# A change to a kernel

A Trainium2 kernel in Tile for eight cores. Each change is traced through the code before it is run; then its result is given, and at the end why.

## The inputs

From the reference program:

~~~python
kernel_name = 'mk_hybrid_d1_jaxref_r8_749510'
~~~

The reference program's inputs, by name, type and shape, before any split over the cores:

~~~text
L0_attn_a_h: bfloat16 [8, 512, 128]
L0_attn_a_Wl: bfloat16 [128, 128]
L0_attn_a_Wr: bfloat16 [128, 128]
L0_attn_a_att_l: bfloat16 [1, 16]
L0_attn_a_att_r: bfloat16 [1, 16]
L0_attn_a_Wf: bfloat16 [128, 128]
L0_attn_a_ln_gamma: bfloat16 [128]
L0_attn_a_ln_beta: bfloat16 [128]
L0_attn_b_Wq: bfloat16 [128, 128]
L0_attn_b_Wk: bfloat16 [128, 128]
L0_attn_b_Wv: bfloat16 [128, 128]
L0_attn_b_Wo: bfloat16 [128, 128]
L0_attn_b_bo: bfloat16 [128]
L0_ffn_router_w: bfloat16 [8, 128]
L0_ffn_w1: bfloat16 [8, 128, 512]
L0_ffn_w2: bfloat16 [8, 512, 128]
~~~

## The kernel

This version passes the check below.

~~~python
import numpy as np
import concourse.bass as bass
from concourse import mybir
F32 = mybir.dt.float32
BF16 = mybir.dt.bfloat16
U32 = mybir.dt.uint32
I32 = mybir.dt.int32
ACT = mybir.ActivationFunctionType
ALU = mybir.AluOpType
AX = mybir.AxisListType
P = 128
EPS = 1e-5
SHIFT, LO, TINY, BIG = 50.0, 1e-30, 1e-37, 1e30
BOUND = ((SHIFT + 81.0) / (128.0 * 8.0 ** -0.5)) ** 8
def input_shard_spec():
    return {"L0_attn_a_h": (("core_a", "core_b", "hbm"), None, None)}
def _consts():
    import ml_dtypes
    bf = ml_dtypes.bfloat16
    p = np.arange(P)
    ident = np.eye(P)
    upper = (p[:, None] < p[None, :]).astype(np.float32)
    incl = upper + ident
    ones = np.ones((P, P))
    block = (p[:, None] // 16 == p[None, :] // 16).astype(np.float32)
    rep16 = (p[:, None] == p[None, :] % 16).astype(np.float32)
    diag = (p[:, None] <= p[None, :]).astype(np.float32)
    off = (p[:, None] > p[None, :]).astype(np.float32)
    sel = (((p[:, None] // 8) % 4) == np.arange(4)[None, :]).astype(np.float32)
    thr = np.broadcast_to(1024.0 * np.arange(9)[None, :], (P, 9))
    iota = np.broadcast_to(np.arange(8.0)[None, :], (P, 8))
    a1 = np.concatenate([ident, block, ones, rep16], 1).astype(bf)
    head = (p[:, None] // 8 == p[None, :] // 8).astype(np.float32)
    a2 = np.concatenate([head, upper, incl, diag, off, -30000.0 * (1 - diag), -30000.0 * (1 - off)], 1).astype(bf)
    f = np.concatenate([sel, thr, iota, np.full((P, 1), EPS), np.ones((P, 1)), ident], 1).astype(np.float32)
    dim = 8
    inv = 1.0 / 10000.0 ** (np.arange(0, dim, 2, dtype=np.float32) / dim)
    fr = np.arange(512, dtype=np.float32)[:, None] * inv[None, :].astype(np.float32)
    emb = np.concatenate([fr, fr], -1)
    cos, sin = np.cos(emb).T, np.sin(emb).T
    sgn = np.where(np.arange(8) < 4, -1.0, 1.0)[:, None]
    cosT = np.tile(cos, (16, 1))
    sinT = np.tile(sin * sgn, (16, 1))
    sc = 8.0 ** -0.5
    cs = np.concatenate([cosT * sc, sinT * sc, cosT, sinT], 1).astype(bf)
    r, e = np.arange(64) // 8, np.arange(64) % 8
    base = np.stack([(e[:, None] < np.arange(8)) | ((e[:, None] == np.arange(8)) & (r[:, None] < k)) for k in range(8)])
    return a1, a2, f, cs, base.astype(np.float32)
def kernel(tc, ins, outs):
    nc = tc.nc
    out = outs[0]
    x_d = ins["L0_attn_a_h"]
    consts = _consts()
    a1_d, a2_d, f_d, cs_d, base_d = (nc.inline_tensor(v, name=f"c_{i}") for i, v in enumerate(consts))
    with (
        tc.sbuf_pool(name="cst", bufs=1) as cst,
        tc.sbuf_pool(name="wk", bufs=2) as wk,
        tc.sbuf_pool(name="hp", bufs=10) as hp,
        tc.psum_pool(name="pb", bufs=2) as pb,
        tc.psum_pool(name="py", bufs=2) as py,
        tc.psum_pool(name="ps", bufs=2) as ps,
    ):
        uid = [0]
        def nm(s):
            uid[0] += 1
            return f"{s}_{uid[0]}"
        def C(shape, dt, name):
            return cst.tile(shape, dt, name=nm(name))
        def B(shape, dt, name):
            return pb.tile(shape, dt, name=nm(name), tag="b")
        def Y(shape, dt, name):
            return py.tile(shape, dt, name=nm(name), tag="y")
        def S(shape, dt, name):
            return ps.tile(shape, dt, name=nm(name), tag="s")
        def load(eng, shape, src, name, dt=BF16):
            t = C(shape, dt, name)
            eng.dma_start(out=t[:], in_=src)
            return t
        nc.scalar.preload_act_table_set("natural_log_exp_and_others")
        x_sb = C([P, 4, P], BF16, "x_sb")
        nc.sync.dma_start(out=x_sb[:].rearrange("p (a b) d -> p a b d", b=2), in_=x_d[0].rearrange("(a p b) d -> p a b d", a=2, b=2))
        wr_raw = load(nc.scalar, [P, P], ins["L0_attn_a_Wr"][:, :], "wr_raw")
        ca = load(nc.sync, [P, 4 * P], a1_d[:, :], "ca")
        ident, block, ones, rep16 = (ca[:, i * P:(i + 1) * P] for i in range(4))
        att16 = load(nc.scalar, [16, 1], ins["L0_attn_a_att_r"][:, :].rearrange("o d -> d o"), "att16")
        wf_raw = load(nc.sync, [P, P], ins["L0_attn_a_Wf"][:, :], "wf_raw")
        cf = load(nc.sync, [P, consts[2].shape[1]], f_d[:, :], "cf", F32)
        sel4, thr, iota, one1 = cf[:, 0:4], cf[:, 4:13], cf[:, 13:21], cf[:, 22:23]
        identf = cf[:, 23:23 + P]
        epsc = C([P, 1], F32, "epsc")
        nc.vector.memset(epsc[:], EPS)
        rw_raw = load(nc.sync, [8, P], ins["L0_ffn_router_w"][:, :], "rw_raw")
        gam = load(nc.sync, [P, P], ins["L0_attn_a_ln_gamma"][:].unsqueeze(0).to_broadcast([P, P]), "gam")
        bet = load(nc.sync, [P, P], ins["L0_attn_a_ln_beta"][:].unsqueeze(0).to_broadcast([P, P]), "bet")
        wq_raw, wk_raw, wv_raw, wo_raw = (load(nc.sync, [P, P], ins["L0_attn_b_" + k][:, :], k) for k in ("Wq", "Wk", "Wv", "Wo"))
        ca2 = load(nc.sync, [P, 7 * P], a2_d[:, :], "ca2")
        w1 = C([P, 8, 512], BF16, "w1")
        w2 = C([P, 8, 4, P], BF16, "w2")
        for n, c in enumerate((0, 4)):
            nc.sync.dma_start(out=w1[:, c:c + 4], in_=ins["L0_ffn_w1"][c:c + 4].rearrange("e d f -> d e f"))
            nc.sync.dma_start(out=w2[:, c:c + 4], in_=ins["L0_ffn_w2"][c:c + 4].rearrange("e (p j) d -> p e j d", j=4))
        head, upper, incl = (ca2[:, i * P:(i + 1) * P] for i in range(3))
        masks, bars = ca2[:, 3 * P:5 * P], ca2[:, 5 * P:7 * P]
        cs = load(nc.sync, [P, 4, 512], cs_d[:, :].rearrange("p (a t) -> p a t", a=4), "cs")
        bo = load(nc.gpsimd, [P, P], ins["L0_attn_b_bo"][:].unsqueeze(0).to_broadcast([P, P]), "bo")
        pid = nc.gpsimd.partition_id()
        before = load(nc.gpsimd, [64, 8], base_d[bass.ds(pid, 1), :, :].rearrange("o p e -> (o p) e"), "before", F32)
        def H(t, a):
            return t[:, 2 * a:2 * a + 2]
        def stats(src, a0, n, mv, by_act=False):
            st = wk.tile([P, 4, 6], F32, name=nm("st"), tag="st")
            for t in range(n):
                nc.vector.bn_stats(st[:, t, :], src[:, a0 + t, :])
            for t in range(n):
                nc.vector.bn_aggr(mv[:, a0 + t, :], st[:, t, :])
            v = mv[:, a0:a0 + n, 1]
            if by_act:
                ln = wk.tile([P, n], F32, name=nm("ln"), tag="ln")
                nc.scalar.activation(ln[:], v, ACT.Ln, bias=epsc[:])
                return nc.scalar.activation(v, ln[:], ACT.Exp, scale=-0.5)
            w = wk.tile([P, n], F32, name=nm("nw_w"), tag="nw_w")
            a = wk.tile([P, n], F32, name=nm("nw_a"), tag="nw_a")
            r = wk.tile([P, n], F32, name=nm("nw_r"), tag="nw_r")
            nc.vector.tensor_scalar(w[:], v, EPS, -0.5, op0=ALU.add, op1=ALU.mult)
            nc.vector.tensor_scalar(r[:].bitcast(I32), w[:].bitcast(I32), -0.5, float(0x5F3759DF - 2**22 - 2**30), op0=ALU.mult, op1=ALU.add)
            for it in range(2):
                for t in range(n):
                    c = slice(t, t + 1)
                    nc.vector.scalar_tensor_tensor(a[:, c], r[:, c], r[:, c], w[:, c], op0=ALU.mult, op1=ALU.mult)
                for t in range(n):
                    c = slice(t, t + 1)
                    nc.vector.scalar_tensor_tensor(v[:, c] if it else r[:, c], a[:, c], 1.5, r[:, c], op0=ALU.add, op1=ALU.mult)
        def normalize(dst, src, mv, a0, n):
            for t in range(a0, a0 + n):
                last = nc.vector.tensor_scalar(dst[:, t, :], src[:, t, :], mv[:, t, 0:1], mv[:, t, 1:2], op0=ALU.subtract, op1=ALU.mult)
            return last
        def transposed(src, name):
            pt = S([P, P], BF16, "pt")
            nc.tensor.transpose(pt[:], src[:], ident)
            w = C([P, P], BF16, name)
            nc.scalar.copy(w[:], pt[:])
            return w
        mv0 = C([P, 4, 2], F32, "mv0")
        stats(x_sb, 0, 4, mv0, by_act=True)
        hn = C([P, 4, P], BF16, "hn")
        normalize(hn, x_sb, mv0, 0, 4)
        WrT = transposed(wr_raw, "WrT")
        attp = S([P, 1], F32, "attp")
        nc.tensor.matmul(attp[:], rep16[0:16, :], att16[:], start=True, stop=True)
        attf = C([P, 1], F32, "attf")
        nc.scalar.copy(attf[:], attp[:])
        Afull = C([P, P], BF16, "Afull")
        nc.scalar.activation(Afull[:], block, ACT.Copy, scale=attf[:, 0:1])
        gp = S([P, P], F32, "gp")
        nc.tensor.matmul(gp[:], wr_raw[:], Afull[:], start=True, stop=True)
        G01 = C([P, P], BF16, "G01")
        nc.scalar.activation(G01[:], gp[:], ACT.Copy, scale=0.01)
        WfT = transposed(wf_raw, "WfT")
        pt = Y([P, 512], BF16, "ptT")
        for t in range(4):
            nc.tensor.transpose(pt[:, t * P:(t + 1) * P], hn[:, t, :], ident)
        hnT = C([P, 512], BF16, "hnT")
        nc.vector.tensor_copy(hnT[:], pt[:])
        frT = Y([P, 512], F32, "frT")
        nc.tensor.matmul(frT[:], WrT[:], hnT[:], start=True, stop=True)
        lk = C([P, 512], BF16, "lk")
        nc.scalar.activation(lk[:], frT[:], ACT.Relu, scale=0.99)
        srT = S([P, 512], F32, "srT")
        nc.tensor.matmul(srT[:], G01[:], hnT[:], start=True, stop=False)
        scored = nc.tensor.matmul(srT[:], Afull[:], lk[:], start=False, stop=True)
        nmax = C([P, 1], F32, "nmax")
        nc.vector.tensor_reduce(nmax[:], srT[:], axis=AX.X, op=ALU.max, negate=True)
        pa = C([P, 512], F32, "pa")
        la = C([P, 1], F32, "la")
        nc.scalar.activation(pa[:], srT[:], ACT.Exp, bias=nmax[:], accum_out=la[:])
        scr = C([P, 512], F32, "scr")
        ctx = C([P, 1], F32, "ctx")
        nc.vector.scalar_tensor_tensor(scr[:], pa[:], 1.0, frT[:], op0=ALU.mult, op1=ALU.mult, accum_out=ctx[:])
        rl = C([P, 1], F32, "rl")
        nc.vector.reciprocal(rl[:], la[:])
        c32 = C([P, 1], F32, "c32")
        chi, clo = C([P, 1], BF16, "chi"), C([P, 1], BF16, "clo")
        nc.vector.tensor_scalar(c32[:], ctx[:], rl[:, 0:1], None, op0=ALU.mult)
        nc.vector.tensor_scalar(chi[:], ctx[:], rl[:, 0:1], None, op0=ALU.mult)
        nc.vector.tensor_tensor(clo[:], c32[:], chi[:], op=ALU.subtract)
        okp = C([P, 1], F32, "okp")
        def rotated(w):
            r = C([P, P], BF16, "rot")
            wv, rv = (t[:].rearrange("p (h u i) -> p h u i", u=2, i=4) for t in (w, r))
            nc.gpsimd.tensor_copy(rv[:, :, 0, :], wv[:, :, 1, :])
            nc.gpsimd.tensor_copy(rv[:, :, 1, :], wv[:, :, 0, :])
            return r
        ws = {}
        g, G = C([P, 2, P], F32, "g"), C([P, 2, P], BF16, "G")
        f = C([P, 2], F32, "f")
        def b_weights():
            for k, raw in (("q", wq_raw), ("ku", wk_raw), ("v", wv_raw), ("o", wo_raw)):
                ws[k] = transposed(raw, "w" + k)
            ws["qr"] = rotated(ws["q"])
            gp = S([P, 2, P], F32, "gp")
            for n, k in enumerate(("q", "ku")):
                nc.tensor.matmul(gp[:, n, :], ws[k][:], ws[k][:], start=True, stop=True)
            nc.scalar.copy(g[:], gp[:])
            nc.gpsimd.tensor_scalar(G[:], g[:], 1e4, -1e4, op0=ALU.min, op1=ALU.max)
            nc.gpsimd.tensor_tensor(G[:], G[:], head.unsqueeze(1).to_broadcast([P, 2, P]), op=ALU.mult)
        def b_norms():
            g2p = S([P, 2, P], F32, "g2p")
            for n in range(2):
                nc.tensor.matmul(g2p[:, n, :], G[:, n, :], G[:, n, :], start=True, stop=True)
            for n in range(2):
                nc.scalar.activation(g[:, n, :], g2p[:, n, :], ACT.Square, accum_out=f[:, n:n + 1])
        def b_bound():
            fb = C([P, 2], BF16, "fb")
            nc.gpsimd.tensor_copy(fb[:], f[:])
            fh_ = S([P, 2], F32, "fhead")
            nc.tensor.matmul(fh_[:], head, fb[:], start=True, stop=True)
            nc.scalar.copy(f[:], fh_[:])
            nc.gpsimd.tensor_scalar(okp[:], f[:, 0:1], f[:, 1:2], BOUND, op0=ALU.mult, op1=ALU.is_le)
        def b_key_weights():
            wk_ok = C([P, P], BF16, "wk_ok")
            nc.gpsimd.tensor_scalar(wk_ok[:], wk_raw[:], okp[:, 0:1], None, op0=ALU.mult)
            ws["k"] = transposed(wk_ok, "wk")
            ws["kr"] = rotated(ws["k"])
        with tc.issue_after(scored.ins):
            b_weights()
        fh = Y([P, P], F32, "fh")
        nc.tensor.matmul(fh[:], chi[:].to_broadcast([P, P]), WfT[:], start=True, stop=False)
        nc.tensor.matmul(fh[:], clo[:].to_broadcast([P, P]), WfT[:], start=False, stop=True)
        xb = C([P, 4, P], F32, "xb")
        nc.gpsimd.tensor_tensor(xb[:], x_sb[:], bet[:].unsqueeze(1).to_broadcast([P, 4, P]), op=ALU.add)
        y = C([P, 4, P], F32, "y")
        z = C([P, 4, P], F32, "z")
        x1 = C([P, 4, P], F32, "x1")
        mv1 = C([P, 4, 2], F32, "mv1")
        def attn_a_y(a):
            for t in (2 * a, 2 * a + 1):
                nc.vector.scalar_tensor_tensor(y[:, t, :], x_sb[:, t, :], mv0[:, t, 1:2], fh[:], op0=ALU.mult, op1=ALU.add)
        def attn_a_tail(a, by_act):
            stats(y, 2 * a, 2, mv1, by_act)
            for t in (2 * a, 2 * a + 1):
                nc.vector.scalar_tensor_tensor(z[:, t, :], y[:, t, :], mv1[:, t, 0:1], gam[:], op0=ALU.subtract, op1=ALU.mult)
            for t in (2 * a, 2 * a + 1):
                nc.vector.scalar_tensor_tensor(x1[:, t, :], z[:, t, :], mv1[:, t, 1:2], xb[:, t, :], op0=ALU.mult, op1=ALU.add)
        rsum = C([8, 1], F32, "rsum")
        rwc = C([8, P], F32, "rwc")
        rwT = C([P, 8], F32, "rwT")
        def router_weights():
            nc.vector.tensor_reduce(rsum[:], rw_raw[:], axis=AX.X, op=ALU.add)
            nc.vector.tensor_scalar(rsum[:], rsum[:], 1.0 / P, None, op0=ALU.mult)
            nc.vector.tensor_scalar(rwc[:], rw_raw[:], rsum[:, 0:1], None, op0=ALU.subtract)
            ptr = S([P, 8], F32, "ptr")
            nc.tensor.transpose(ptr[:], rwc[:], identf[0:8, 0:8])
            nc.vector.tensor_copy(rwT[:], ptr[:])
        def warm(n, after):
            w = B([P, 4, 256], F32, "warm")
            with tc.issue_after(after.ins):
                for i in range(n):
                    nc.tensor.matmul(w[:, i % 4, :], ident, ca[:, 0:256], start=True, stop=True)
        class Moe:
            def __init__(self, x_in, dst):
                self.x_in, self.dst = x_in, dst
                self.mv = C([P, 4, 2], F32, "mv")
                self.xn = C([P, 4, P], BF16, "xn")
                self.xTf = C([P, 4, P], F32, "xTf")
                self.xnT = C([P, 4, P], BF16, "xnT")
                self.top = C([P, 4, 8], F32, "top")
                self.idx = C([P, 4, 8], U32, "idx")
                self.mk = C([P, 4, 2, 8], BF16, "mk")
                self.M = C([P, 4, 8], BF16, "M")
                self.ybf = C([P, 2, 8, 2, P], BF16, "ybf")
                self.D = C([P, 4, 8, P], BF16, "D")
                self.cw = C([P, 4, 8], F32, "cw")
                self.cwb = C([P, 4, 8], BF16, "cwb")
                self.sum = C([P, 4, P], F32, "sum")
            def prep(self, a, by_act=False, fill=False):
                pf = S([P, 2, P], F32, "pf")
                for b in range(2):
                    t_ = nc.tensor.transpose(pf[:, b, :], self.x_in[:, 2 * a + b, :], identf)
                self.rstd = stats(self.x_in, 2 * a, 2, self.mv, by_act)
                if fill:
                    warm(8, t_)
                normalize(self.xn, self.x_in, self.mv, 2 * a, 2)
                pt = S([P, 2, P], BF16, "ptx")
                for b in range(2):
                    t_ = nc.tensor.transpose(pt[:, b, :], self.xn[:, 2 * a + b, :], ident)
                if fill:
                    warm(2, t_)
                nc.vector.tensor_copy(H(self.xnT, a), pt[:])
                nc.vector.tensor_copy(H(self.xTf, a), pf[:])
            def route(self, a):
                lg = S([P, 2, 8], F32, "lg")
                for b in range(2):
                    nc.tensor.matmul(lg[:, b, :], self.xTf[:, 2 * a + b, :], rwT[:], start=True, stop=True)
                for b in range(2):
                    nc.vector.max(self.top[:, 2 * a + b, :], lg[:, b, :])
                for b in range(2):
                    nc.vector.max_index(self.idx[:, 2 * a + b, :], self.top[:, 2 * a + b, :], lg[:, b, :])
                mk = H(self.mk, a)
                nc.vector.tensor_tensor(mk, H(self.idx, a)[:, :, 0:2].unsqueeze(3).to_broadcast([P, 2, 2, 8]),
                                        iota.unsqueeze(1).unsqueeze(1).to_broadcast([P, 2, 2, 8]), op=ALU.is_equal)
                nc.vector.tensor_tensor(H(self.M, a), mk[:, :, 0, :], mk[:, :, 1, :], op=ALU.add)
            def counts(self, ok=None):
                n = P + (2 if ok is not None else 0)
                M = self.M
                cp = S([8, n], F32, "cp")
                for t in range(4):
                    nc.tensor.matmul(cp[:, 0:P], M[:, t, :], ones, start=t == 0, stop=t == 3, skip_group_check=True)
                if ok is not None:
                    nc.tensor.matmul(cp[:, P:n], ones[:, 0:8], ok, start=True, stop=True, skip_group_check=True)
                cnt = C([8, n], F32, "cnt")
                nc.vector.tensor_copy(cnt[:], cp[:])
                allc = C([64, n], F32, "allc")
                with tc.collective(replica_groups=[list(range(8))], shared_outs=[allc[:]], sems=1) as cc:
                    (recv,) = cc.sems
                    inc = cc.remote_dma_broadcast_einops(allc[:], cnt[:], remote_sem=recv, repeat="R p f -> S (R p) f")
                    cc.wait_inc(recv, inc, acquire=[allc[:]])
                rk = S([P, 2, 2, 8], F32, "rk")
                Mv = M[:].rearrange("p (a b) e -> p a b e", b=2)
                def mm(o, l, r, **kw):
                    nc.tensor.matmul(o, l, r, skip_group_check=True, **kw)
                mm(rk[:], upper, Mv[:, :, 1:2, :].to_broadcast([P, 2, 2, 8]), start=True, stop=False)
                mm(rk[:, :, 0, :], upper, Mv[:, :, 0, :], start=False, stop=False)
                mm(rk[:, :, 1, :], incl, Mv[:, :, 0, :], start=False, stop=False)
                for b in range(2):
                    mm(rk[:, 1, :, :], ones, Mv[:, 0, b:b + 1, :].to_broadcast([P, 2, 8]), start=False, stop=False)
                top, wt = self.top, C([P, 4, 2], F32, "wt")
                nc.vector.tensor_tensor(wt[:, :, 0], top[:, :, 0], top[:, :, 1], op=ALU.subtract)
                nc.vector.tensor_tensor(wt[:, :, 0], wt[:, :, 0], self.mv[:, :, 1], op=ALU.mult)
                nc.scalar.activation(wt[:, :, 0], wt[:, :, 0], ACT.Tanh, scale=0.5)
                nc.vector.tensor_scalar(wt[:, :, 1], wt[:, :, 0], -0.5, 0.5, op0=ALU.mult, op1=ALU.add)
                nc.vector.tensor_scalar(wt[:, :, 0], wt[:, :, 0], 0.5, 0.5, op0=ALU.mult, op1=ALU.add)
                mm(rk[:], allc[:, 0:P], before[:].unsqueeze(1).unsqueeze(1).to_broadcast([64, 2, 2, 8]), start=False, stop=True)
                rk4 = rk[:].rearrange("p a b e -> p (a b) e")
                mkr = C([P, 4, 2, 8], F32, "mkr")
                nc.vector.tensor_tensor(mkr[:], self.mk[:], rk4.unsqueeze(2).to_broadcast([P, 4, 2, 8]), op=ALU.mult)
                pos = C([P, 8], F32, "pos")
                nc.vector.tensor_reduce(pos[:], mkr[:].rearrange("p t k e -> p (t k) e"), axis=AX.X, op=ALU.add)
                ge = C([P, 8, 9], F32, "ge")
                nc.vector.tensor_tensor(ge[:], pos[:].unsqueeze(2).to_broadcast([P, 8, 9]), thr.unsqueeze(1).to_broadcast([P, 8, 9]), op=ALU.is_ge)
                oh = C([P, 8, 8], F32, "oh")
                nc.vector.tensor_tensor(oh[:], ge[:, :, 0:8], ge[:, :, 1:9], op=ALU.subtract)
                nc.vector.tensor_tensor(oh[:], oh[:], wt[:].rearrange("p t k -> p (t k)").unsqueeze(2).to_broadcast([P, 8, 8]), op=ALU.mult)
                ohv = oh[:].rearrange("p (t k) c -> p t k c", k=2)
                nc.vector.tensor_tensor(self.cw[:], ohv[:, :, 0, :], ohv[:, :, 1, :], op=ALU.add)
                nc.vector.tensor_copy(self.cwb[:], self.cw[:])
                return allc
            def up(self, a, c):
                hps = B([P, 4, 256], F32, "hps")
                for j in range(4):
                    nc.tensor.matmul(hps[:, j, :], w1[:, c, j::4], H(self.xnT, a).rearrange("p b q -> p (b q)"), start=True, stop=True)
                ht = hp.tile([P, 4, 2, P], BF16, name=nm("ht"), tag="ht")
                self.last = nc.scalar.activation(ht[:].rearrange("p j b q -> p (j b q)"), hps[:].rearrange("p j q -> p (j q)"), ACT.Gelu)
                return ht
            def down(self, a, c, ht, keep, pool):
                if c >= keep:
                    yp = Y([P, 2, P], F32, "yd")
                else:
                    if c % 2 == 0:
                        self.yp = Y([P, 2, 2, P], F32, "yp")
                    yp = self.yp[:, c % 2]
                for b in range(2):
                    for j in range(4):
                        nc.tensor.matmul(yp[:, b, :], ht[:, j, b, :], w2[:, c, j, :], start=j == 0, stop=j == 3)
                d, s = H(self.dst, a), H(self.sum, a)
                if c >= keep:
                    for b in range(2):
                        nc.vector.scalar_tensor_tensor(d[:, b, :] if c == 7 else s[:, b, :], yp[:, b, :], self.cw[:, 2 * a + b, c:c + 1],
                                                       s[:, b, :], op0=ALU.mult, op1=ALU.add)
                elif c % 2:
                    nc.scalar.copy(self.ybf[:, a, c - 1:c + 1], self.yp[:])
                if c == keep - 1:
                    self.gather(a, keep, d if keep == 8 else s, pool)
            def gather(self, a, n, d, pool):
                D = H(self.D, a)
                for b, lo, hi, eng in pool:
                    eng.tensor_tensor(D[:, b, lo:hi], ident.unsqueeze(1).to_broadcast([P, hi - lo, P]),
                                      self.cwb[:, 2 * a + b, lo:hi].unsqueeze(2).to_broadcast([P, hi - lo, P]), op=ALU.mult)
                acc = S([P, 2, P], F32, "acc")
                for b in range(2):
                    for c in range(n):
                        nc.tensor.matmul(acc[:, b, :], D[:, b, c, :], self.ybf[:, a, c, b, :], start=c == 0, stop=c == n - 1)
                nc.vector.tensor_tensor(d, acc[:], H(self.x_in, a), op=ALU.add)
            def work(self, a, keep, pool):
                return [(lambda c=c: self.up(a, c), lambda ht, c=c: self.down(a, c, ht, keep, pool)) for c in range(8)]
        x2 = C([P, 4, P], F32, "x2")
        xq = C([P, 4, P], BF16, "xq")
        xqT = C([P, 512], BF16, "xqT")
        qk = C([P, 2, 512], BF16, "qk")
        k4 = C([P, 4, 512], BF16, "k4")
        va = C([P, 4, 16, 9], BF16, "va")
        nc.gpsimd.memset(va[:], 1.0)
        shift = C([P, 1], F32, "shift")
        nc.gpsimd.memset(shift[:], -SHIFT)
        tiny = C([1, P], BF16, "tiny")
        nc.gpsimd.memset(tiny[:], TINY)
        sums = C([1, 32, 9], BF16, "sums")
        nc.gpsimd.memset(sums[:], 0.0)
        nc.gpsimd.memset(sums[:, :, 8], 1.0)
        x2b = C([P, 4, P], F32, "x2b")
        mv2 = C([P, 4, 2], F32, "mv2")
        okb = C([P, 2], F32, "okb")
        okh = C([P, 2], BF16, "okh")
        ready = [None]
        def b_qk(a, wk_, wkr_):
            sl = slice(256 * a, 256 * a + 256)
            pa_ = S([P, 2, 256], F32, "qk_a")
            nc.tensor.matmul(pa_[:, 0, :], ws["q"][:], xqT[:, sl], start=True, stop=True)
            nc.tensor.matmul(pa_[:, 1, :], wk_[:], xqT[:, sl], start=True, stop=True)
            t1 = wk.tile([P, 2, 256], BF16, name=nm("t1"), tag="t1")
            nc.vector.tensor_tensor(t1[:], pa_[:], cs[:, 0:4:2, sl], op=ALU.mult)
            pr_ = S([P, 2, 256], F32, "qk_r")
            nc.tensor.matmul(pr_[:, 0, :], ws["qr"][:], xqT[:, sl], start=True, stop=True)
            nc.tensor.matmul(pr_[:, 1, :], wkr_[:], xqT[:, sl], start=True, stop=True)
            t2 = wk.tile([P, 2, 256], BF16, name=nm("t2"), tag="t2")
            nc.vector.tensor_tensor(t2[:], pr_[:], cs[:, 1:4:2, sl], op=ALU.mult)
            nc.vector.tensor_tensor(qk[:, :, sl], t1[:], t2[:], op=ALU.add)
            for i in range(4):
                ready[0] = nc.vector.tensor_scalar(k4[:, i, sl], qk[:, 1, sl], sel4[:, i:i + 1], None, op0=ALU.mult)
        def b_prep(a, by_act=False):
            stats(x2, 2 * a, 2, mv2, by_act)
            normalize(xq, x2, mv2, 2 * a, 2)
            nc.gpsimd.tensor_tensor(H(x2b, a), H(x2, a), bo[:].unsqueeze(1).to_broadcast([P, 2, P]), op=ALU.add)
            pt = S([P, 2, P], BF16, "ptq")
            for b in range(2):
                nc.tensor.transpose(pt[:, b, :], xq[:, 2 * a + b, :], ident)
            sl = slice(256 * a, 256 * a + 256)
            nc.vector.tensor_copy(xqT[:, sl].rearrange("p (q b) -> p b q", b=2), pt[:])
            b_qk(a, ws["k"], ws["kr"])
            vp = S([P, 2, P], F32, "vp")
            for n in range(2):
                nc.tensor.matmul(vp[:, n, :], xqT[:, (2 * a + n) * P:(2 * a + n + 1) * P], ws["v"][:], start=True, stop=True)
            nc.vector.tensor_copy(va[:, 2 * a:2 * a + 2, :, 0:8], vp[:].rearrange("p n (h d) -> p n h d", d=8))
        def new_op():
            op = Y([P, 2, 16, 9], F32, "op")
            nc.tensor.matmul(op[:].rearrange("p n h d -> p (n h d)"), tiny[:], sums[:].rearrange("o h d -> o (h d)"), start=True, stop=False, skip_group_check=True)
            return op
        def b_attend(a, on_pe):
            op = new_op()
            blocks = [(0, 0, 256), (1, 128, 128)] if a == 0 else [(1, 256, 128), (2, 256, 256), (3, 384, 128)]
            units = []
            for j, q0, nq in blocks:
                per = 512 // nq
                banks = [(j, q0, nq, g, range(i, i + per)) for i in range(0, 4, per) for g in range(4)]
                units += [banks[n:n + 2] for n in range(0, len(banks), 2)]
            last = [None]
            def scores(u):
                sp = B([P, 2, 512], F32, "sp")
                j, q0, nq = u[0][:3]
                m0 = q0 - j * P
                barred = units.index(u) in on_pe
                if barred:
                    for b in range(2):
                        nc.tensor.matmul(sp[:, b, :], ident, bars[:, m0:m0 + nq].unsqueeze(1).to_broadcast([P, 512 // nq, nq]),
                                         start=True, stop=False, skip_group_check=True)
                for n in range(len(u[0][4])):
                    for b, (j, q0, nq, g, hs) in enumerate(u):
                        gs = slice(32 * g, 32 * g + 32)
                        nc.tensor.matmul(sp[:, b, n * nq:(n + 1) * nq], k4[gs, hs[n], j * P:(j + 1) * P], qk[gs, 0, q0:q0 + nq],
                                         start=not barred, stop=True, tile_position=(32 * g, 0), skip_group_check=barred)
                pr = hp.tile([P, 2, 512], BF16, name=nm("pr"), tag="ht")
                last[0] = nc.scalar.activation(pr[:].rearrange("p a q -> p (a q)"), sp[:].rearrange("p a q -> p (a q)"), ACT.Exp, bias=shift[:])
                if barred:
                    return pr
                prv = pr[:].rearrange("p a (n q) -> p (a n) q", q=nq)
                with tc.issue_after(ready[0].ins):
                    nc.vector.tensor_tensor(prv, prv, masks[:, m0:m0 + nq].unsqueeze(1).to_broadcast([P, 1024 // nq, nq]), op=ALU.mult)
                return pr
            def values(u, pr):
                for b, (j, q0, nq, g, hs) in enumerate(u):
                    for n, i in enumerate(hs):
                        for q in range(0, nq, P):
                            qb = (q0 + q) // P - 2 * a
                            h = 4 * g + i
                            nc.tensor.matmul(op[:, qb, h, :], pr[:, b, n * nq + q:n * nq + q + P], va[:, j, h, :],
                                             start=False, stop=True, skip_group_check=True)
            stream([(lambda u=u: scores(u), lambda pr, u=u: values(u, pr)) for u in units])
            return op, last[0]
        def b_attend_safe(a):
            op = new_op()
            neg = C([P, 2, P], F32, "neg")
            nc.vector.tensor_scalar(neg[:, 0, :], upper, BIG, -BIG, op0=ALU.mult, op1=ALU.add)
            nc.vector.tensor_scalar(neg[:, 1, :], upper, -BIG, None, op0=ALU.mult)
            for qb in (2 * a, 2 * a + 1):
                k0 = 1 if qb == 0 else 0
                blocks = range(k0, 2)
                for g in range(4):
                    gs = slice(32 * g, 32 * g + 32)
                    sp = B([P, 4, 2, P], F32, "sps")
                    for i in range(4):
                        nc.tensor.matmul(sp[:, i, k0:2, :], qk[gs, 0, qb * P:(qb + 1) * P], k4[gs, i, (qb - 1 + k0) * P:(qb + 1) * P],
                                         start=True, stop=True, tile_position=(32 * g, 0))
                    sm = wk.tile([P, 4, 2, P], F32, name=nm("sm"), tag="sm")
                    nc.vector.tensor_tensor(sm[:, :, k0:2, :], sp[:, :, k0:2, :], neg[:, k0:2, :].unsqueeze(1).to_broadcast([P, 4, 2 - k0, P]), op=ALU.add)
                    mx = wk.tile([P, 4], F32, name=nm("mx"), tag="mx")
                    nc.vector.tensor_reduce(mx[:], sm[:, :, k0:2, :], axis=AX.XY, op=ALU.max, negate=True)
                    pr = hp.tile([P, 4, 2, P], BF16, name=nm("prs"), tag="ht")
                    pt = S([P, 4, 2, P], BF16, "pts")
                    for i in range(4):
                        nc.scalar.activation(pr[:, i, k0:2, :], sm[:, i, k0:2, :], ACT.Exp, bias=mx[:, i:i + 1])
                        for kb in blocks:
                            nc.tensor.transpose(pt[:, i, kb, :], pr[:, i, kb, :], ident)
                    pk = hp.tile([P, 4, 2, P], BF16, name=nm("pks"), tag="ht")
                    nc.vector.tensor_copy(pk[:, :, k0:2, :], pt[:, :, k0:2, :])
                    for i in range(4):
                        for kb in blocks:
                            h = 4 * g + i
                            nc.tensor.matmul(op[:, qb - 2 * a, h, :], pk[:, i, kb, :], va[:, qb - 1 + kb, h, :],
                                             start=False, stop=True, skip_group_check=True)
            return op
        def b_out(a, op, x3, watch):
            rl2 = wk.tile([P, 2, 16], F32, name=nm("rl2"), tag="rl2")
            nc.vector.reciprocal(rl2[:], op[:, :, :, 8])
            ob = wk.tile([P, 2, P], BF16, name=nm("ob"), tag="ob")
            nc.vector.tensor_tensor(ob[:].rearrange("p n (h d) -> p n h d", d=8), op[:, :, :, 0:8], rl2[:].unsqueeze(3).to_broadcast([P, 2, 16, 8]), op=ALU.mult)
            if watch:
                t = wk.tile([P, 2, 16], F32, name=nm("okt"), tag="okt")
                nc.vector.scalar_tensor_tensor(t[:], op[:, :, :, 8], LO, ones[:, 0:32].rearrange("p (n h) -> p n h", n=2), op0=ALU.is_ge, op1=ALU.mult,
                                               accum_out=okb[:, a:a + 1])
                nc.vector.tensor_tensor(okh[:, a:a + 1], okb[:, a:a + 1], okp[:], op=ALU.mult)
            pt = S([P, 2, P], BF16, "pto")
            for n in range(2):
                nc.tensor.transpose(pt[:, n, :], ob[:, n, :], ident)
            obT = wk.tile([P, 256], BF16, name=nm("obT"), tag="obT")
            nc.vector.tensor_copy(obT[:], pt[:].rearrange("p n q -> p (n q)"))
            pp = S([P, 2, P], F32, "pp")
            for b in range(2):
                nc.tensor.matmul(pp[:, b, :], obT[:, b::2], ws["o"][:], start=True, stop=True)
            nc.vector.tensor_tensor(H(x3, a), pp[:], H(x2b, a), op=ALU.add)
        def stream(work, lag=2):
            held = []
            for first, second in work:
                held.append((second, first()))
                if len(held) > lag:
                    f, r = held.pop(0)
                    f(r)
            for f, r in held:
                f(r)
        def store(x4, a):
            every = C([P, 8, 256], BF16, "every")
            with tc.collective(replica_groups=[list(range(8))], shared_outs=[every[:]], sems=1) as cc:
                (recv,) = cc.sems
                inc = cc.remote_dma_broadcast_einops(every[:], H(x4, a).rearrange("p t d -> p (t d)"), remote_sem=recv, repeat="R p f -> S p R f")
                cc.wait_inc(recv, inc, acquire=[every[:]])
            ov = out[:, :, :].rearrange("r (a p b) d -> a p r (b d)", a=2, b=2)[a]
            nc.sync.dma_start(out=ov[:, 0:4], in_=every[:, 0:4, :])
            nc.scalar.dma_start(out=ov[:, 4:8], in_=every[:, 4:8, :])
        m1 = Moe(x1, x2)
        router_weights()
        attn_a_y(0)
        attn_a_tail(0, True)
        m1.prep(0, True, True)
        with tc.issue_after(m1.rstd.ins):
            nc.scalar.preload_act_table_set("gelu_and_others")
            b_norms()
            attn_a_y(1)
            attn_a_tail(1, False)
            m1.prep(1)
            m1.route(0)
            m1.route(1)
            m1.counts()
            b_bound()
            b_key_weights()
            first = ((0, 0, 8, nc.vector), (1, 0, 6, nc.gpsimd), (1, 6, 8, nc.vector))
            stream(m1.work(0, 8, first))
            b_prep(0)
            stream(m1.work(1, 6, ((0, 0, 6, nc.gpsimd), (1, 0, 6, nc.gpsimd))), 1)
        with tc.issue_after(m1.last.ins):
            nc.scalar.preload_act_table_set("natural_log_exp_and_others")
            b_prep(1)
        x3 = C([P, 4, P], F32, "x3")
        x4 = C([P, 4, P], BF16, "x4")
        m2 = Moe(x3, x4)
        with tc.issue_after(m1.last.ins):
            op0, _ = b_attend(0, (0, 1, 2, 3, 4, 5))
            b_out(0, op0, x3, True)
            m2.prep(0, True)
            m2.rstd0 = m2.rstd
            m2.route(0)
            op1, last = b_attend(1, ())
        b_out(1, op1, x3, True)
        m2.prep(1)
        m2.route(1)
        with tc.issue_after(last.ins), tc.issue_after(m2.rstd0.ins):
            nc.scalar.preload_act_table_set("gelu_and_others")
            allc = m2.counts(okh[:])
            fp = S([1, 2], F32, "fp")
            nc.tensor.matmul(fp[:], one1[0:64, :], allc[:, P:P + 2], start=True, stop=True)
            fs = C([1, 1], F32, "fs")
            fl = C([1, 1], I32, "fl")
            nc.vector.tensor_reduce(fs[:], fp[:], axis=AX.X, op=ALU.add)
            nc.vector.tensor_scalar(fl[:], fs[:], 2.0 * 64 * 32 * P - 0.5, None, op0=ALU.is_lt)
            flag = nc.values_load(fl[0:1, 0:1], min_val=0, max_val=1)
            stream(m2.work(0, 8, first))
            store(x4, 0)
            stream(m2.work(1, 6, ((0, 0, 6, nc.vector), (1, 0, 6, nc.gpsimd))), 1)
            store(x4, 1)
        with tc.If(flag > 0):
            x3s = C([P, 4, P], F32, "x3s")
            x4s = C([P, 4, P], BF16, "x4s")
            m3 = Moe(x3s, x4s)
            kur = rotated(ws["ku"])
            for a in range(2):
                b_qk(a, ws["ku"], kur)
                b_out(a, b_attend_safe(a), x3s, False)
                m3.prep(a)
                m3.route(a)
            m3.counts()
            for a in range(2):
                stream(m3.work(a, 8, first))
                store(x4s, a)
~~~

## The check

Each version is built for the chip and then run in the instruction-level simulator with its race detector on. The run must end, and the outputs must be finite and agree with the reference within bounds. A version can fail by a data race, a semaphore race, a deadlock, NaN or inf, wrong values, a read of memory that it has not written, or a refusal by the build. The simulator fills memory that was never written with NaN and refuses most reads of bytes that still belong to an earlier tile. Tile gives a tile its slot at its first write; tiles of one tag take their slots in the order in which the code first writes them, while other ready work may be reordered; a deadlock over slots is found when the kernel is built.

## Change 1, to the kernel above

~~~diff
--- before.py
+++ after.py
@@ -183,23 +183,28 @@
         nc.vector.tensor_scalar(c32[:], ctx[:], rl[:, 0:1], None, op0=ALU.mult)
         nc.vector.tensor_scalar(chi[:], ctx[:], rl[:, 0:1], None, op0=ALU.mult)
         nc.vector.tensor_tensor(clo[:], c32[:], chi[:], op=ALU.subtract)
-        okp = C([P, 1], F32, "okp")
+        okp, selok = C([P, 1], F32, "okp"), C([P, 4], F32, "selok")
         def rotated(w):
             r = C([P, P], BF16, "rot")
-            wv, rv = (t[:].rearrange("p (h u i) -> p h u i", u=2, i=4) for t in (w, r))
+            wv, rv = (t.rearrange("p (h u i) -> p h u i", u=2, i=4) for t in (w, r[:]))
             nc.gpsimd.tensor_copy(rv[:, :, 0, :], wv[:, :, 1, :])
             nc.gpsimd.tensor_copy(rv[:, :, 1, :], wv[:, :, 0, :])
-            return r
+            return r[:]
         ws = {}
         g, G = C([P, 2, P], F32, "g"), C([P, 2, P], BF16, "G")
         f = C([P, 2], F32, "f")
         def b_weights():
-            for k, raw in (("q", wq_raw), ("ku", wk_raw), ("v", wv_raw), ("o", wo_raw)):
-                ws[k] = transposed(raw, "w" + k)
-            ws["qr"] = rotated(ws["q"])
+            pt = S([P, 4, P], BF16, "ptw")
+            wT = C([P, 4, P], BF16, "wT")
+            for n, (k, raw) in enumerate((("q", wq_raw), ("k", wk_raw), ("v", wv_raw), ("o", wo_raw))):
+                nc.tensor.transpose(pt[:, n, :], raw[:], ident)
+                ws[k] = wT[:, n, :]
+            nc.scalar.copy(wT[:], pt[:])
+            for k in "qk":
+                ws[k + "r"] = rotated(ws[k])
             gp = S([P, 2, P], F32, "gp")
-            for n, k in enumerate(("q", "ku")):
-                nc.tensor.matmul(gp[:, n, :], ws[k][:], ws[k][:], start=True, stop=True)
+            for n, k in enumerate(("q", "k")):
+                nc.tensor.matmul(gp[:, n, :], ws[k], ws[k], start=True, stop=True)
             nc.scalar.copy(g[:], gp[:])
             nc.gpsimd.tensor_scalar(G[:], g[:], 1e4, -1e4, op0=ALU.min, op1=ALU.max)
             nc.gpsimd.tensor_tensor(G[:], G[:], head.unsqueeze(1).to_broadcast([P, 2, P]), op=ALU.mult)
@@ -216,11 +221,7 @@
             nc.tensor.matmul(fh_[:], head, fb[:], start=True, stop=True)
             nc.scalar.copy(f[:], fh_[:])
             nc.gpsimd.tensor_scalar(okp[:], f[:, 0:1], f[:, 1:2], BOUND, op0=ALU.mult, op1=ALU.is_le)
-        def b_key_weights():
-            wk_ok = C([P, P], BF16, "wk_ok")
-            nc.gpsimd.tensor_scalar(wk_ok[:], wk_raw[:], okp[:, 0:1], None, op0=ALU.mult)
-            ws["k"] = transposed(wk_ok, "wk")
-            ws["kr"] = rotated(ws["k"])
+            nc.gpsimd.tensor_scalar(selok[:], sel4, okp[:, 0:1], None, op0=ALU.mult)
         with tc.issue_after(scored.ins):
             b_weights()
         fh = Y([P, P], F32, "fh")
@@ -272,13 +273,15 @@
                 self.cw = C([P, 4, 8], F32, "cw")
                 self.cwb = C([P, 4, 8], BF16, "cwb")
                 self.sum = C([P, 4, P], F32, "sum")
-            def prep(self, a, by_act=False, fill=False):
+            def lead(self, a, by_act=False, fill=False):
                 pf = S([P, 2, P], F32, "pf")
                 for b in range(2):
                     t_ = nc.tensor.transpose(pf[:, b, :], self.x_in[:, 2 * a + b, :], identf)
-                self.rstd = stats(self.x_in, 2 * a, 2, self.mv, by_act)
+                (nc.scalar.copy if by_act else nc.vector.tensor_copy)(H(self.xTf, a), pf[:])
                 if fill:
                     warm(8, t_)
+            def prep(self, a, by_act=False, fill=False):
+                self.rstd = stats(self.x_in, 2 * a, 2, self.mv, by_act)
                 normalize(self.xn, self.x_in, self.mv, 2 * a, 2)
                 pt = S([P, 2, P], BF16, "ptx")
                 for b in range(2):
@@ -286,7 +289,6 @@
                 if fill:
                     warm(2, t_)
                 nc.vector.tensor_copy(H(self.xnT, a), pt[:])
-                nc.vector.tensor_copy(H(self.xTf, a), pf[:])
             def route(self, a):
                 lg = S([P, 2, 8], F32, "lg")
                 for b in range(2):
@@ -323,6 +325,12 @@
                 mm(rk[:, :, 1, :], incl, Mv[:, :, 0, :], start=False, stop=False)
                 for b in range(2):
                     mm(rk[:, 1, :, :], ones, Mv[:, 0, b:b + 1, :].to_broadcast([P, 2, 8]), start=False, stop=False)
+                self.slots = allc, rk
+                return allc
+            def weights(self):
+                allc, rk = self.slots
+                def mm(o, l, r, **kw):
+                    nc.tensor.matmul(o, l, r, skip_group_check=True, **kw)
                 top, wt = self.top, C([P, 4, 2], F32, "wt")
                 nc.vector.tensor_tensor(wt[:, :, 0], top[:, :, 0], top[:, :, 1], op=ALU.subtract)
                 nc.vector.tensor_tensor(wt[:, :, 0], wt[:, :, 0], self.mv[:, :, 1], op=ALU.mult)
@@ -343,7 +351,6 @@
                 ohv = oh[:].rearrange("p (t k) c -> p t k c", k=2)
                 nc.vector.tensor_tensor(self.cw[:], ohv[:, :, 0, :], ohv[:, :, 1, :], op=ALU.add)
                 nc.vector.tensor_copy(self.cwb[:], self.cw[:])
-                return allc
             def up(self, a, c):
                 hps = B([P, 4, 256], F32, "hps")
                 for j in range(4):
@@ -401,21 +408,21 @@
         okb = C([P, 2], F32, "okb")
         okh = C([P, 2], BF16, "okh")
         ready = [None]
-        def b_qk(a, wk_, wkr_):
+        def b_qk(a, sel):
             sl = slice(256 * a, 256 * a + 256)
             pa_ = S([P, 2, 256], F32, "qk_a")
-            nc.tensor.matmul(pa_[:, 0, :], ws["q"][:], xqT[:, sl], start=True, stop=True)
-            nc.tensor.matmul(pa_[:, 1, :], wk_[:], xqT[:, sl], start=True, stop=True)
+            nc.tensor.matmul(pa_[:, 0, :], ws["q"], xqT[:, sl], start=True, stop=True)
+            nc.tensor.matmul(pa_[:, 1, :], ws["k"], xqT[:, sl], start=True, stop=True)
             t1 = wk.tile([P, 2, 256], BF16, name=nm("t1"), tag="t1")
             nc.vector.tensor_tensor(t1[:], pa_[:], cs[:, 0:4:2, sl], op=ALU.mult)
             pr_ = S([P, 2, 256], F32, "qk_r")
-            nc.tensor.matmul(pr_[:, 0, :], ws["qr"][:], xqT[:, sl], start=True, stop=True)
-            nc.tensor.matmul(pr_[:, 1, :], wkr_[:], xqT[:, sl], start=True, stop=True)
+            nc.tensor.matmul(pr_[:, 0, :], ws["qr"], xqT[:, sl], start=True, stop=True)
+            nc.tensor.matmul(pr_[:, 1, :], ws["kr"], xqT[:, sl], start=True, stop=True)
             t2 = wk.tile([P, 2, 256], BF16, name=nm("t2"), tag="t2")
             nc.vector.tensor_tensor(t2[:], pr_[:], cs[:, 1:4:2, sl], op=ALU.mult)
             nc.vector.tensor_tensor(qk[:, :, sl], t1[:], t2[:], op=ALU.add)
             for i in range(4):
-                ready[0] = nc.vector.tensor_scalar(k4[:, i, sl], qk[:, 1, sl], sel4[:, i:i + 1], None, op0=ALU.mult)
+                ready[0] = nc.vector.tensor_scalar(k4[:, i, sl], qk[:, 1, sl], sel[:, i:i + 1], None, op0=ALU.mult)
         def b_prep(a, by_act=False):
             stats(x2, 2 * a, 2, mv2, by_act)
             normalize(xq, x2, mv2, 2 * a, 2)
@@ -425,10 +432,10 @@
                 nc.tensor.transpose(pt[:, b, :], xq[:, 2 * a + b, :], ident)
             sl = slice(256 * a, 256 * a + 256)
             nc.vector.tensor_copy(xqT[:, sl].rearrange("p (q b) -> p b q", b=2), pt[:])
-            b_qk(a, ws["k"], ws["kr"])
+            b_qk(a, selok)
             vp = S([P, 2, P], F32, "vp")
             for n in range(2):
-                nc.tensor.matmul(vp[:, n, :], xqT[:, (2 * a + n) * P:(2 * a + n + 1) * P], ws["v"][:], start=True, stop=True)
+                nc.tensor.matmul(vp[:, n, :], xqT[:, (2 * a + n) * P:(2 * a + n + 1) * P], ws["v"], start=True, stop=True)
             nc.vector.tensor_copy(va[:, 2 * a:2 * a + 2, :, 0:8], vp[:].rearrange("p n (h d) -> p n h d", d=8))
         def new_op():
             op = Y([P, 2, 16, 9], F32, "op")
@@ -524,7 +531,7 @@
             nc.vector.tensor_copy(obT[:], pt[:].rearrange("p n q -> p (n q)"))
             pp = S([P, 2, P], F32, "pp")
             for b in range(2):
-                nc.tensor.matmul(pp[:, b, :], obT[:, b::2], ws["o"][:], start=True, stop=True)
+                nc.tensor.matmul(pp[:, b, :], obT[:, b::2], ws["o"], start=True, stop=True)
             nc.vector.tensor_tensor(H(x3, a), pp[:], H(x2b, a), op=ALU.add)
         def stream(work, lag=2):
             held = []
@@ -548,22 +555,25 @@
         router_weights()
         attn_a_y(0)
         attn_a_tail(0, True)
+        m1.lead(0, True, True)
         m1.prep(0, True, True)
         with tc.issue_after(m1.rstd.ins):
             nc.scalar.preload_act_table_set("gelu_and_others")
             b_norms()
             attn_a_y(1)
             attn_a_tail(1, False)
-            m1.prep(1)
+            m1.lead(1)
             m1.route(0)
             m1.route(1)
             m1.counts()
+            m1.prep(1)
+            m1.weights()
             b_bound()
-            b_key_weights()
             first = ((0, 0, 8, nc.vector), (1, 0, 6, nc.gpsimd), (1, 6, 8, nc.vector))
-            stream(m1.work(0, 8, first))
-            b_prep(0)
-            stream(m1.work(1, 6, ((0, 0, 6, nc.gpsimd), (1, 0, 6, nc.gpsimd))), 1)
+            work = m1.work(0, 6, ((0, 0, 6, nc.vector), (1, 0, 6, nc.gpsimd)))
+            last = m1.work(1, 4, ((0, 0, 4, nc.gpsimd), (1, 0, 4, nc.gpsimd)))
+            work += last[:2] + [(lambda: b_prep(0), lambda r: None)] + last[2:]
+            stream(work)
         with tc.issue_after(m1.last.ins):
             nc.scalar.preload_act_table_set("natural_log_exp_and_others")
             b_prep(1)
@@ -573,16 +583,19 @@
         with tc.issue_after(m1.last.ins):
             op0, _ = b_attend(0, (0, 1, 2, 3, 4, 5))
             b_out(0, op0, x3, True)
+            m2.lead(0)
             m2.prep(0, True)
             m2.rstd0 = m2.rstd
             m2.route(0)
             op1, last = b_attend(1, ())
         b_out(1, op1, x3, True)
-        m2.prep(1)
+        m2.lead(1)
         m2.route(1)
         with tc.issue_after(last.ins), tc.issue_after(m2.rstd0.ins):
             nc.scalar.preload_act_table_set("gelu_and_others")
             allc = m2.counts(okh[:])
+            m2.prep(1)
+            m2.weights()
             fp = S([1, 2], F32, "fp")
             nc.tensor.matmul(fp[:], one1[0:64, :], allc[:, P:P + 2], start=True, stop=True)
             fs = C([1, 1], F32, "fs")
@@ -598,13 +611,14 @@
             x3s = C([P, 4, P], F32, "x3s")
             x4s = C([P, 4, P], BF16, "x4s")
             m3 = Moe(x3s, x4s)
-            kur = rotated(ws["ku"])
             for a in range(2):
-                b_qk(a, ws["ku"], kur)
+                b_qk(a, sel4)
                 b_out(a, b_attend_safe(a), x3s, False)
+                m3.lead(a)
                 m3.prep(a)
                 m3.route(a)
             m3.counts()
+            m3.weights()
             for a in range(2):
                 stream(m3.work(a, 8, first))
                 store(x4s, a)
~~~

### Trace

1. The diff, hunk by hunk.
 - `selok` [P,4] F32 is added beside `okp`. `rotated` takes and returns access patterns.
 - `b_weights` packs four transposes in one S tile `ptw` and copies them once to `wT` [P,4,P] BF16. Key "ku" becomes "k", and "kr" is rotated here.
 - `b_bound` writes `selok`; `b_key_weights` and `wk_ok` go.
 - `prep` is split: `lead` does the fp32 transposes, the `xTf` copy and `warm(8)`; `prep` keeps stats, normalize and `xnT`.
 - `counts` ends after the local rank matmuls and stores `self.slots`; `weights` does the rest.
 - `b_qk` takes `sel`; its callers pass `selok` or `sel4`.
 - The m1 schedule: `lead(1)`, routes, counts, `prep(1)`, weights; then one stream of 17 items with keep 6 and 4 and `b_prep(0)` inside.
 - m2 and m3 use the new calls; `kur` goes.

2. `ptw`: 4 × 128 × 2 B = 1024 B per partition, inside one 2 KiB bank. The four transposes fill disjoint column ranges, each an even number of 2-byte elements at a 256 B offset. The Trainium skill's PSUM page says such a transpose never accumulates and that unit-step pairs land at their own addresses, so sharing the bank costs no data. `nc.scalar.copy(wT[:], pt[:])` reads all 512 columns, all written. ScalarE may read bf16 from PSUM.

3. Does any key of `ws` go missing? "q","k","v","o" come from the loop and "qr","kr" from `ws[k + "r"] = rotated(ws[k])`. The readers are `rotated` (q,k), `b_qk` (q,k,qr,kr), `b_prep` (v), `b_out` (o) and the `gp` loop (q,k). "ku" has no reader left, since `kur` and `b_qk(a, ws["ku"], kur)` are removed. `ws[k] = wT[:, n, :]` is taken before the copy is issued, but it is only a view; the GpSimd and TensorE reads are traced after `nc.scalar.copy`. GpSimd reads SBUF `wT`, not PSUM.

4. Is `okp` on k4 the same value as on the weights? Formerly row p of `wk_raw`, which is output feature p, was scaled by `okp[p]`, and after the transpose it is column p of the weights, hence partition p of k. `k4[:, i, sl]` now multiplies partition p by `selok[p,i] = sel4[p,i]*okp[p]`. Rotation stays inside a head of 8 (`u=2, i=4`), and `head` makes `okp` constant over those 8, so the rotated term gets the same factor. `okp` is 0 or 1, so no rounding differs. `selok` is written in `b_bound`, called before the stream holding `b_prep(0)`. The operands are F32 SBUF with a [P,1] scalar, legal on GpSimd. The fallback uses `sel4` with unscaled keys, as the old `ku` path computed.

5. `lead` and `prep`: are both `t_` bound? Each function has its own transpose loop before its `warm`. `m1.lead(0, True, True)` copies `pf` on ScalarE with Copy, which the skill's ScalarE page lists as filler present in every table set. `m1.rstd` is set by `prep(0, True, True)` before `m1.rstd.ins` is evaluated. `prep(1)` later sets it to None, after that use. `m2.rstd0` is saved before `m2.prep(1)`. m3 never uses `rstd.ins`.

6. Does routing need anything now late? `route` reads `xTf` and `rwT`; both halves of `xTf` come from `lead(0)` and `lead(1)`, traced before. Of the object's own fields, `counts` reads only `M`. The statistic `self.mv[:, :, 1]` for all four tiles is read in `weights`. For m1, `prep(1)` precedes `weights()`; for m2 likewise; for m3 both preps are in the loop. No early read exists.

7. Can `rk` lose its slot or its partial sum? S has two slots. For m1 the first writes run: g2p, pf(1), lg, lg, cp, rk, ptx(1), fhead. `cp` is freed by `nc.vector.tensor_copy(cnt[:], cp[:])`, so ptx(1) takes that slot while rk keeps its own. rk's final `mm(... stop=True)` needs `allc`, and `allc` depends on cnt and the peers, not on ptx or fhead. ptx is freed by the `xnT` copy. No cycle forms. ptx clears has_written bits only in its own bank, so rk's open group accumulates. In m2 the order is cp, rk, ptx, fp: fp waits for ptx or rk, both of which end.

8. `weights` names: `allc, rk` come from `self.slots`, `mm` is redefined, and `before`, `thr`, `self.mk` are unchanged. `counts` still returns `allc` for `fp`. The wait `cc.wait_inc(recv, inc, acquire=[allc[:]])` is untouched, so semaphore counts do not move.

9. The stream with lag 2, run by hand. Trip 0 runs up(0,0); trip 1 up(0,1); trip 2 up(0,2), then down(0,0). Trip 9 runs up(1,1), then pops item 7, down(0,7), which writes `d`, the first half of x2. Trip 10 runs `b_prep(0)` first, reading `H(x2,0)`: is it complete? Items 0 to 7 have had their second part by trip 9, so yes. Trip 10 then pops item 8, down(1,0). The `lambda r: None` pops at trip 12. Trip 16 runs up(1,7), setting `self.last`; the tail drains down(1,6) and down(1,7) before `b_prep(1)` is written.

10. keep=6, a=0: c=0..5 fill three shared `yp` pairs; `c == 5` copies c 4 and 5 to `ybf` and then gathers n=6. The pool gives D 0:6 for b=0 and b=1, all that is read. The sum lands in `s`; c=6 updates `s`, c=7 writes `d`. keep=4, a=1: gather at c=3 with D 0:4; c=4,5,6 update `s`, c=7 writes `d`. A `yd` tile is 1 KiB and a `yp` tile 2 KiB, one bank each. Could `self.yp` cross halves? down(0,5) is called before down(1,0), so each pair is complete before the name is rebound.

11. Slots in the stream: at most three `ht` are held against 10; each `hps` is freed by its Gelu. `b_prep(0)` uses S tiles ptq, qk_a, qk_r, vp, each freed by a VectorE read that needs no later tile. A `yp` half-filled at trip 10 waits only for up(1,1)'s `ht`, already issued. PSUM stays 4+2+2 = 8 banks.

12. SBUF: `wT` 1024 B replaces four 256 B weights; `wk_ok`, the scaled `wk` and `kur` go; `selok` adds 32 B (16 B, padded). Use falls.

13. Weighing: no fault was found. The riskiest new access is the late final matmul into `rk` with `ptx` written in between, closed by `nc.vector.tensor_copy(cnt[:], cp[:])`, which frees the other slot. Next is `b_prep(0)` inside the stream, closed by the lag count of step 9. The version is expected to pass.

Verdict before the run: it passes the check (chance of passing: 89 in 100).

### Result

The version passed the check.

## Why change 1 passed

A near version read memory that it had not written, or went out of bounds:

~~~text
concourse.bass_interp.WorkerFailure: Worker process crashed during simulation: 1 (exit code 1), 2 (exit code 1), 3 (exit code 1), 4 (exit code 1), 5 (exit code 1), 6 (exit code 1), 7 (exit code 1), 8 (exit code 1)
Worker 1 raised RuntimeError: Attempt to read data for sbuf tensor mv_80_277 (id: 75) accessed memory that's partially uninitialized
(The other workers' errors are in this exception's `raised`, and on stderr.)
~~~

From that version to this one:

~~~diff
--- before.py
+++ after.py
@@ -326,4 +326,10 @@
                 for b in range(2):
                     mm(rk[:, 1, :, :], ones, Mv[:, 0, b:b + 1, :].to_broadcast([P, 2, 8]), start=False, stop=False)
+                self.slots = allc, rk
+                return allc
+            def weights(self):
+                allc, rk = self.slots
+                def mm(o, l, r, **kw):
+                    nc.tensor.matmul(o, l, r, skip_group_check=True, **kw)
                 top, wt = self.top, C([P, 4, 2], F32, "wt")
                 nc.vector.tensor_tensor(wt[:, :, 0], top[:, :, 0], top[:, :, 1], op=ALU.subtract)
@@ -346,5 +352,4 @@
                 nc.vector.tensor_tensor(self.cw[:], ohv[:, :, 0, :], ohv[:, :, 1, :], op=ALU.add)
                 nc.vector.tensor_copy(self.cwb[:], self.cw[:])
-                return allc
             def up(self, a, c):
                 hps = B([P, 4, 256], F32, "hps")
@@ -563,4 +568,5 @@
             m1.counts()
             m1.prep(1)
+            m1.weights()
             b_bound()
             first = ((0, 0, 8, nc.vector), (1, 0, 6, nc.gpsimd), (1, 6, 8, nc.vector))
@@ -590,4 +596,5 @@
             allc = m2.counts(okh[:])
             m2.prep(1)
+            m2.weights()
             fp = S([1, 2], F32, "fp")
             nc.tensor.matmul(fp[:], one1[0:64, :], allc[:, P:P + 2], start=True, stop=True)
@@ -612,4 +619,5 @@
                 m3.route(a)
             m3.counts()
+            m3.weights()
             for a in range(2):
                 stream(m3.work(a, 8, first))
~~~

The place most likely to break is the read of `self.mv[:, :, 1]` in the gate weights, which covers all four tiles. Only `stats`, inside `prep`, writes `mv`, two tiles per call, and `lead` does not touch it. Change 1 moves `m1.prep(1)` and `m2.prep(1)` behind `counts`, so at `m1.counts()` only tiles 0 and 1 of `mv` are written.

What keeps this right is the split: `counts` ends at `self.slots = allc, rk`, and the read stands in `weights`, called after `m1.prep(1)` and after `m2.prep(1)`. In m3 both preps run in the loop before `m3.counts()`.

The near version has the same late `prep(1)` but leaves that block inside `counts`. Its run stopped with `mv_80_277` "partially uninitialized". The reader is not named, but the code fixes it. `nm` numbers names in call order, and its 80th name is the `mv` of `m1`; `stats` and `normalize` read only tiles that `stats` has just written. That leaves `nc.vector.tensor_tensor(wt[:, :, 0], wt[:, :, 0], self.mv[:, :, 1], op=ALU.mult)` in `m1.counts()`, which reads all four tiles while two are unwritten. In the kernel before the change, `m1.prep(1)` preceded `m1.counts()`.

The deciding rule, from the stated check and the message, is that every byte which a VectorE operand like this one reads must have been written earlier. Tile orders accesses by the code's order and cannot wait for a write traced later.

On a chip. No chip run of this version is shown, and a pass in the simulator leaves that open.

The trace in hindsight. The forecast was right. Step 6 decided it: it names `self.mv[:, :, 1]` as a read of all four tiles in `weights` and places `prep(1)` before it for m1 and m2, which is exactly what the near version lacked. Step 13 ranked the late matmul into `rk` as riskiest instead, though the near version's failure lay in `mv`. The counts hold on recounting: 17 stream items, `down(0,7)` popped at trip 9 before `b_prep(0)` at trip 10, gathers at c 5 and c 3, eight PSUM banks. The pass settles the slot question at the build, and the open `rk` and `selok` questions for the drawn inputs in the simulator only.

To carry over. When a preparation call is moved behind a routine that shares its object, list every field the moved call writes and check each read in that routine, over its full slice, against the new order.
